# A change to a kernel

A Trainium2 kernel in raw Bass. Each change is traced through the code before it is run; then its result is given, and at the end why.

## The inputs

From the reference program:

~~~python
kernel_name = 'mk_cond_resid_d2_seqx_r8_9a8d7d'
~~~

The reference program's inputs, by name, type and shape:

~~~text
x: float32 [128, 32, 256]
itok_Bx257_0_4111: int32 [128, 257]
itok_B_37_3939: int32 [128]
itok_B_0_7: int32 [128]
fside_8xS_0: float32 [8, 32]
L0_cond_Wq: float32 [256, 256]
L0_cond_Wk: float32 [128, 256]
L0_cond_Wv: float32 [128, 256]
L0_cond_Wo: float32 [256, 256]
L0_cond_q_norm_scale: float32 [32]
L0_cond_k_norm_scale: float32 [32]
L0_cond_k_blocks: float32 [4112, 4, 16, 32]
L0_cond_v_blocks: float32 [4112, 4, 16, 32]
L1_cond_weights: float32 [8, 32, 32]
~~~

## The kernel

This version passes the check below. Parts that the changes do not touch are left out, as marked.

~~~python
from contextlib import ExitStack
import concourse.bass as bass
from concourse import mybir
ALU = mybir.AluOpType
ACT = mybir.ActivationFunctionType
AX = mybir.AxisListType.X
F32 = mybir.dt.float32
BF16 = mybir.dt.bfloat16
I32 = mybir.dt.int32
I16 = mybir.dt.int16
P = 128
B, T, D = 128, 32, 256
G, M, HD = 4, 2, 32
HALF = HD // 2
GH = G * HD
BLOCK = 16
NBLK = 257
CBLK = 16 * NBLK
WINDOW = 128
TILES = B * T // P
SEEN_AT = 7
BT = P // T
ROW = 2 * GH
PAIR = 2
NR = 80
WIN = PAIR * NR
NSUB = 8
NW = 3
JW = WINDOW // BLOCK + 3
RB = BLOCK // PAIR
RING = 8
LAG = 1
GT = 4
NGRP = TILES // GT
SCALE = float(D) ** -0.5
EPS = 1e-6
BIG = 2.0 ** 100
MISS = 131072.0
MAGIC = 12582912.0
INV2PI = 0.15915494309189535
TWO_PI = (6.28125, 0.00193500518798828125, 3.019915981956753e-07)
HALF_PI = 1.5707963267948966
PI_IN = 3.1415925
CONST_COLS = [("iota", NBLK), ("upos", WIN), ("inv", HALF), ("jwin", JW), ("tcol", 1), ("batch", 1), ("oprow", RB), ("eps", 1),
              ("ident", P), ("dmask", T), ("blk1", P), ("bdm", BT), ("earlier", 5 * P)]
CO = {}
NCONST = 0
for _name, _w in CONST_COLS:
    CO[_name] = (NCONST, NCONST + _w)
    NCONST += _w
def attention_kernel(nc, xT, x, table, p0, p0T, subj, wkvT, wqT, woT, qs, ks, cache, wsub, consts, sel4, out):
    blk_dram = nc.dram_tensor("block_scratch", [B, JW], F32, kind="Internal").ap()
    ws_dram = nc.dram_tensor("subject_scratch", [B, HD * (HD + 1)], F32, kind="Internal").ap()
    merged = nc.dram_tensor("merged_blocks", [B * NW * BLOCK, ROW], F32, kind="Internal").ap()
    mask_dram = nc.dram_tensor("mask_scratch", [TILES, T, BT, WIN], BF16, kind="Internal").ap()
    with ExitStack() as ctx:
        def sb(name, shape, dt=F32):
            return ctx.enter_context(nc.sbuf_tensor(name, shape, dt))
        def sem(name):
            return ctx.enter_context(nc.semaphore(name))
        bank = [ctx.enter_context(nc.psum_tensor(f"bank{i}", [P, 512], F32)) for i in range(8)]
        cst = sb("cst", [P, NCONST])
        sel4_sb = sb("sel4_sb", [BT, P])
        wkv = sb("wkv", [P, 2, 2 * GH])
        wq = sb("wq", [P, 2, 2 * GH])
        wo = sb("wo", [P, M, D])
        qs_sb = sb("qs_sb", [P, HD])
        ks_sb = sb("ks_sb", [P, HD])
        tab_i = sb("tab_i", [P, NBLK], I32)
# ... lines 70 to 112 left out
        minus_sn = ang
        ccss = {w: (sb(f"cc_{w}", [P, TILES, HD]), sb(f"ss_{w}", [P, TILES, HD])) for w in "kq"}
        mask = [sb(f"mask{i}", [P, BT, WIN], BF16) for i in range(2)]
        wsg = sb("wsg", [P, TILES, HD + 1])
        sq = sb("sq", [P, 2, GT * 2 * GH])
        ra = sb("ra", [P, 2, GT * 2 * GH])
        ssum = sb("ssum", [P, 2, GT * 8])
        rms = sb("rms", [P, 2, GT * 8])
        rin = sb("rin", [P, 2, GT * 8])
        nrm_rb = sb("nrm_rb", [P, 2, 2, GT * 2 * GH])
        nrm, rb = nrm_rb[:, 0, :, :], nrm_rb[:, 1, :, :]
        wall = ra[:, :, :].rearrange("p k n -> p (k n)")[:, 0:HD * (HD + 1)]
        qT = sb("qT", [P, TILES, M, P])
        kv_all = sb("kv_all", [P, RING, PAIR, 2, GH])
# ... lines 127 to 140 left out
        xin = [a[:, 0:D] for a in (tab, junk)]
        x1 = [nrm[:, i, 0:D] for i in range(2)]
        ob = [nrm[:, i, D:2 * D] for i in range(2)]
        wbd = [sb(f"wbd{i}", [P, BT, HD]) for i in range(2)]
        def c(name):
            return cst[:, CO[name][0]:CO[name][1]]
        ident = c("ident")
        cst_in = sem("cst_in")
# ... lines 149 to 153 left out
        wrow_in = sem("wrow_in")
        blk_in = [sem(f"blk_in{i}") for i in range(2)]
        blk_out = [sem(f"blk_out{w}") for w in range(NW)]
        subj_in = sem("subj_in")
        ws_got = sem("ws_got")
        ws_stored = sem("ws_stored")
        mask_out = sem("mask_out")
        mask_in = [sem(f"mask_in{i}") for i in range(2)]
# ... lines 162 to 174 left out
        dst_ps = sem("dst_ps")
        sidx_rdy = sem("sidx_rdy")
        bounds_rdy = sem("bounds_rdy")
        mrow_rdy = sem("mrow_rdy")
# ... lines 179 to 181 left out
        sin_done = sem("sin_done")
        rope_rdy = sem("rope_rdy")
        zeroed = sem("zeroed")
        proj_done = sem("proj_done")
        sq_done = sem("sq_done")
        ss_done = sem("ss_done")
        rms_done = sem("rms_done")
        rin_done = sem("rin_done")
        nrm_done = sem("nrm_done")
        vcopy = sem("vcopy")
        ra_done = sem("ra_done")
        rb_done = sem("rb_done")
        rope_done = sem("rope_done")
        qt_ps = sem("qt_ps")
        qt_done = sem("qt_done")
        scat = sem("scat")
        old_in = [sem(f"old_in{i}") for i in range(RING)]
        win_in = [sem(f"win_in{i}") for i in range(RING)]
        gcur_done = sem("gcur_done")
        pool_passed = sem("pool_passed")
        dve_passed = sem("dve_passed")
        kt_ps = sem("kt_ps")
        kt_done = sem("kt_done")
        s_done = sem("s_done")
        sm_done = sem("sm_done")
        exp_done = sem("exp_done")
        pt_ps = sem("pt_ps")
        pt_done = sem("pt_done")
        pv_done = sem("pv_done")
        rinv_done = sem("rinv_done")
        rdiag_done = sem("rdiag_done")
        r_done = sem("r_done")
        rbc_done = sem("rbc_done")
        on_done = sem("on_done")
        wo_done = sem("wo_done")
        x1_done = sem("x1_done")
        l1_done = sem("l1_done")
        ob_done = sem("ob_done")
        qbd_done = sem("qbd_done")
        wbd_done = sem("wbd_done")
        x_in = [sem(f"x_in{i}") for i in range(2)]
        o_out = [sem(f"o_out{i}") for i in range(2)]
        block = ctx.enter_context(nc.Block())
        NB1 = 2 * NGRP
        proj_bank = [(bank[a], bank[a + 1]) for a in (0, 2, 6)]
        def alone(eng, sem_):
            eng.sem_inc(sem_, 1)
        def runs(emit):
            def driver(eng):
                emit(0, True, False)
                with eng.Fori(1, B // 8 - 1) as it:
                    emit(it, False, False)
                emit(B // 8 - 1, False, True)
            return driver
        @block.sync
        def _(sp):
            sp.dma_start(tab_i[:, :], table).then_inc(idx_in, 16)
            sp.dma_start(p0_i[:, 0:1], p0.rearrange("(b o) -> b o", o=1)).then_inc(idx_in, 16)
            sp.dma_start(subj_i[:, :], subj.rearrange("(b o) -> b o", o=1)).then_inc(subj_in, 16)
            sp.dma_start(cst[:, :], consts).then_inc(cst_in, 16)
            def load_xt(grp):
                sp.dma_start(qT[:, grp * GT:(grp + 1) * GT, :, :], xT[:, grp * GT:(grp + 1) * GT, :, :]).then_inc(xt_in[grp], 16)
            load_xt(0)
            load_xt(1)
            sp.wait_ge(blk_rdy, 1)
            sp.dma_start(blk_dram, blkw[:, :]).then_inc(blk_stored, 16)
            sp.wait_ge(blk_stored, 16)
            sp.dma_start(wrow[:, :, :].rearrange("p b j -> p (b j)"),
                         blk_dram.rearrange("b j -> (b j)").partition_broadcast(P)).then_inc(wrow_in, 16)
            load_xt(2)
            sp.wait_ge(ws_got, 16)
            sp.dma_start(ws_dram, wall).then_inc(ws_stored, 16)
            sp.wait_ge(ws_stored, 16)
            for q in range(BT):
                sp.dma_start(wsg[q * HD:(q + 1) * HD, :, :],
                             ws_dram.rearrange("(i q) (c e) -> q c i e", q=BT, c=HD)[q]).then_inc(ws_in, 16)
            sp.wait_ge(blk_in[1], 16)
            load_xt(3)
            sp.wait_ge(blk_out[0], 16)
            load_xt(4)
            sp.wait_ge(blk_out[2], 16)
            for grp in range(5, NGRP):
                load_xt(grp)
            sp.wait_ge(mask_out, 16 * BT)
            def load_mask(tile, k):
                for g in range(G):
                    sp.dma_start(mask[k][g * T:(g + 1) * T, :, :].rearrange("t q w -> t (q w)"),
                                 mask_dram[bass.ds(tile, 1), :, :, :].rearrange("i t q w -> (i t) (q w)"))\
                        .then_inc(mask_in[k], 16)
            def load_x(tile, k):
                sp.dma_start(xin[k][:, :], x[bass.ts(tile, P), :]).then_inc(x_in[k], 16)
            def step(it, first, last_):
                for k in range(2):
                    tile = it * 2 + k
                    if not last_:
                        sp.wait_ge(sm_done, tile * 4 + 4)
                        load_mask(tile + 2, k)
                        sp.wait_ge(x1_done, tile + 1)
                        load_x(tile + 2, k)
                    sp.wait_ge(ob_done, tile + 1)
                    sp.dma_start(out[bass.ts(tile, P), :], ob[k][:, :]).then_inc(o_out[k], 16)
            for k in range(2):
                load_mask(k, k)
                load_x(k, k)
            runs(step)(sp)
            for k in range(2):
                sp.wait_ge(o_out[k], 16 * (TILES // 2))
        @block.gpsimd
        def _(pool):
            pool.wait_ge(subj_in, 16)
            pool.indirect_dma_start(wall, None, wsub, bass.IndirectOffsetOnAxis(ap=subj_i[:, :], axis=0),
                                    bounds_check=NSUB - 1, oob_is_err=False).then_inc(ws_got, 16)
            for i in range(2):
                pool.memset(qbd[i][:, :, :, :], 0.0).then_inc(zeroed, 1)
                pool.wait_ge(zeroed, 2 * i + 1)
                pool.memset(pT[i][64:P, :, :, :], 0.0).then_inc(zeroed, 1)
                pool.wait_ge(zeroed, 2 * i + 2)
            pool.memset(kv_all[64:P, :, :, :, :], 0.0).then_inc(zeroed, 1)
            pool.wait_ge(zeroed, 5)
            def fetch_blocks(i, w):
                pool.indirect_dma_start(blk_st[i], None, cache.rearrange("(r a) c -> r (a c)", a=BLOCK),
                                        bass.IndirectOffsetOnAxis(ap=blk_i[:, w:w + 1], axis=0),
                                        bounds_check=CBLK - 1, oob_is_err=False).then_inc(blk_in[i], 16)
            def store_blocks(i, w):
                pool.wait_ge(blk_in[i], 16)
                pool.dma_start(merged.rearrange("(b w o) c -> b w (o c)", w=NW, o=BLOCK)[:, w, :], blk_st[i])\
                    .then_inc(blk_out[w], 16)
            pool.wait_ge(blk_rdy, 1)
            fetch_blocks(0, 0)
            pool.wait_ge(wrow_in, 16)
            fetch_blocks(1, 2)
            store_blocks(0, 0)
            def tables(w, sc_):
                cc, ss = ccss[w]
                lo_b, hi_b = (sc_[:, h * HALF:(h + 1) * HALF].rearrange("p (o d) -> p o d", o=1)
                              .broadcast_to([P, TILES, HALF]) for h in range(2))
                pool.tensor_tensor(cc[:, :, 0:HALF], cs[:, :, :], lo_b, ALU.mult)
                pool.tensor_tensor(cc[:, :, HALF:HD], cs[:, :, :], hi_b, ALU.mult)
                pool.tensor_tensor(ss[:, :, 0:HALF], minus_sn[:, :, :], hi_b, ALU.mult)
                pool.tensor_tensor(ss[:, :, HALF:HD], sn[:, :, :], lo_b, ALU.mult).then_inc(rope_rdy, 1)
            pool.wait_ge(scales_rdy, 1)
            pool.wait_ge(sin_done, 3)
            tables("k", ks_sb)
            store_blocks(1, 2)
            store_blocks(1, 1)
            tables("q", qs_sb)
            def scatter(i):
                pool.indirect_dma_start(merged, bass.IndirectOffsetOnAxis(ap=sidx[:, i:i + 1], axis=0), kvn[:, i, :], None,
                                        bounds_check=B * NW * BLOCK - 1, oob_is_err=False).then_inc(scat, 16)
            def rope_a(grp, k, w, heads, cnt):
                pool.wait_ge(nrm_done, cnt + 1)
                n = GT * heads * HD
                a = nrm[:, k, 0:n].rearrange("p (t h d) -> p t h d", t=GT, h=heads)
                cc = ccss[w][0][:, bass.ts(grp, GT), :].rearrange("p t (o d) -> p t o d", o=1).broadcast_to([P, GT, heads, HD])
                pool.tensor_tensor(ra[:, k, 0:n].rearrange("p (t h d) -> p t h d", t=GT, h=heads), a, cc, ALU.mult)\
                    .then_inc(ra_done, 1)
            pool.wait_ge(rope_rdy, 2)
            pool.wait_ge(ws_stored, 16)
            sent = 0
            for grp in range(2 * NGRP):
                if grp >= 2:
                    pool.wait_ge(rope_done, grp - 1)
                if grp < NGRP:
                    rope_a(grp, grp % 2, "k", G, grp)
                else:
                    rope_a(grp - NGRP, grp % 2, "q", 2 * G, grp)
                if grp == 2:
                    for w in range(NW):
                        pool.wait_ge(blk_out[w], 16)
                    pool.wait_ge(sidx_rdy, 1)
                goal = 2 * (grp - 2) if 2 < grp <= NGRP else 12 + (5 * (grp - NGRP) + 1) // 2 if grp > NGRP else 0
                for i in range(sent, min(TILES, goal)):
                    if i % GT == 0:
                        pool.wait_ge(rope_done, i // GT + 1)
                        pool.wait_ge(vcopy, 2 * (i // GT) + 2)
                    scatter(i)
                sent = max(sent, goal)
            for i in range(sent, TILES):
                scatter(i)
            def gather_old(index, k):
                pool.indirect_dma_start(kv[k][0:NR, :, :, :].rearrange("p a b c -> p (a b c)"), None,
                                        cache.rearrange("(r a) c -> r (a c)", a=PAIR),
                                        bass.IndirectOffsetOnAxis(ap=index, axis=0),
                                        bounds_check=CBLK * RB - 1, oob_is_err=False).then_inc(old_in[k], 16)
            def gather_new(index, k):
                pool.indirect_dma_start(kv[k][0:NR, :, :, :].rearrange("p a b c -> p (a b c)"), None,
                                        merged.rearrange("(r a) c -> r (a c)", a=PAIR),
                                        bass.IndirectOffsetOnAxis(ap=index, axis=0),
                                        bounds_check=B * NW * RB - 1, oob_is_err=False).then_inc(win_in[k], 16)
            pool.wait_ge(gidx_rdy, 1)
            pool.wait_ge(zeroed, 5)
            for n in range(4):
                gather_old(gidx[:, 0, n:n + 1], n)
            pool.wait_ge(scat, 16 * TILES)
            for n in range(RING - LAG):
                pool.wait_ge(old_in[n], 16)
                gather_new(gidx[:, 1, n:n + 1], n)
                if n + 4 < RING:
                    gather_old(gidx[:, 0, n + 4:n + 5], n + 4)
            def step(it, first, last_):
                for k in range(2):
                    tile = it * 2 + k
                    if not last_:
                        pool.wait_ge(gcur_done, tile + 1)
                    for j in range(4):
                        if not last_:
                            pool.wait_ge(pv_done, tile * 4 + (j + 1))
                            alone(pool, pool_passed)
                            gather_old(gcur[k][:, 0, j:j + 1], 4 * k + j)
                        if last_ and (k == 1 or j >= LAG):
                            continue
                        kn, jn = (k, j - LAG) if j >= LAG else (1 - k, j + 4 - LAG)
                        pool.wait_ge(old_in[4 * kn + jn], 16 * (it + (1 if kn > k else 2)))
                        alone(pool, pool_passed)
                        gather_new(gidx[:, 1, 4 + jn:5 + jn] if first and kn > k else gcur[kn][:, 1, jn:jn + 1], 4 * kn + jn)
            runs(step)(pool)
        @block.scalar
        def _(act):
            act.dma_start(small_i[:, 0, :], p0T).then_inc(small_in, 16)
            act.dma_start(sel4_sb[:, :], sel4).then_inc(small_in, 16)
            act.dma_start(wkv[:, :, :], wkvT.rearrange("(c p) n -> p c n", p=P)).then_inc(w_in, 16)
            act.dma_start(wq[:, :, :], wqT.rearrange("(c p) n -> p c n", p=P)).then_inc(w_in, 16)
            act.dma_start(wo[:, :, :], woT.rearrange("(m p) n -> p m n", p=P)).then_inc(w_in, 16)
            act.dma_start(qs_sb[:, :], qs.partition_broadcast(P)).then_inc(w_in, 16)
            act.dma_start(ks_sb[:, :], ks.partition_broadcast(P)).then_inc(w_in, 16)
            u2 = c("upos").rearrange("p (e n) -> p e n", e=PAIR)
            NLOW = WINDOW // PAIR
            def masks(tiles):
                for i in tiles:
                    nc.scalar.activation(mrow[:, i, :, 0:NLOW], u2[:, :, 0:NLOW], ACT.Relu, bias=lo[:, i:i + 1], scale=-BIG)
                    nc.scalar.activation(mrow[:, i, :, NLOW:NR], u2[:, :, NLOW:NR], ACT.Relu, bias=hi[:, i:i + 1], scale=BIG)\
                        .then_inc(mrow_rdy, 1)
            def store_masks():
                act.wait_ge(mrow_rdy, TILES)
                for q in range(BT):
                    act.dma_start(mask_dram[:, :, q, :].rearrange("i t w -> t i w"),
                                  mrow[q * T:(q + 1) * T, :, :, :].rearrange("p i e n -> p i (e n)")).then_inc(mask_out, 16)
# ... lines 419 to 426 left out
            def root(grp_cnt, k, n):
                act.wait_ge(ss_done, grp_cnt + 1)
                nc.scalar.activation(rms[:, k, 0:n], ssum[:, k, 0:n], ACT.Sqrt, bias=c("eps"), scale=1.0 / HD)\
                    .then_inc(rms_done, 1)
            def squares(cnt):
                k = cnt % 2
                for h in range(2):
# ... lines 434 to 440 left out
                    if cnt == NGRP // 2 and h == 0:
                        act.wait_ge(blk_out[1], 16)
                        act.wait_ge(blk_out[2], 16)
                    if cnt < NGRP:
                        nc.scalar.activation(sq[:, k, h * 2 * GH:(h + 1) * 2 * GH].rearrange("p (t n) -> p t n", t=2),
                                             src[:, :, 0:GH], ACT.Square).then_inc(sq_done, 1)
                        nc.scalar.activation(kvn[:, slice(cnt * GT + 2 * h, cnt * GT + 2 * h + 2), GH:ROW], src[:, :, GH:2 * GH], ACT.Copy)\
                            .then_inc(vcopy, 1)
                    else:
                        nc.scalar.activation(sq[:, k, h * 4 * GH:(h + 1) * 4 * GH], ps[:, :], ACT.Square)\
                            .then_inc(sq_done, 1)
            def evac(grp):
                for h in range(2):
                    act.wait_ge(qt_ps, 2 * grp + h + 1)
                    nc.scalar.activation(qT[:, slice(grp * GT + 2 * h, grp * GT + 2 * h + 2), :, :].rearrange("p t m q -> p (t m q)"),
                                         bank[4 + h][:, :], ACT.Copy).then_inc(qt_done, 1)
# ... lines 457 to 459 left out
            for cnt in range(2 * NGRP):
# ... lines 461 to 464 left out
                elif cnt == 6:
                    store_masks()
                root(cnt, cnt % 2, GT * G if cnt < NGRP else GT * 2 * G)
                if cnt >= NGRP + 3:
                    evac(cnt - NGRP - 3)
            for grp in range(NGRP - 3, NGRP):
                evac(grp)
            def kt_evac(m, k):
                act.wait_ge(kt_ps, m + 1)
                nc.scalar.activation(kT[k][:, :, :].rearrange("p b (e n) -> p (b e) n", e=PAIR),
                                     bank[4][:, :].rearrange("p (b n) -> p b n", b=4)[:, :, 0:NR],
                                     ACT.Copy).then_inc(kt_done, 1)
            def make_qbd(tile, k):
                for g in range(G):
                    ins = nc.scalar.activation(qbd[k][g * HD:(g + 1) * HD, :, :, g * T:(g + 1) * T],
                                               qT[g * HD:(g + 1) * HD, bass.ds(tile, 1), :, :].rearrange(
                                                   "p o m (q t) -> p (o q) m t", q=BT), ACT.Copy, scale=-1.0)
                    if g == G - 1:
                        ins.then_inc(qbd_done, 1)
# ... lines 484 to 512 left out
        def _(dve):
            n_chain = [0]
            def link(ins):
                n_chain[0] += 1
                ins.then_inc(chain, 1)
                dve.wait_ge(chain, n_chain[0])
            V = nc.vector
# ... lines 520 to 531 left out
            dve.wait_ge(cst_in, 16)
            link(V.tensor_scalar(slot[:, :], c("jwin"), pra[:, 1:2], 0.0, ALU.add, ALU.max))
            link(V.tensor_scalar(slot[:, :], slot[:, :], float(NBLK - 1), None, ALU.min))
            for j in range(JW):
                link(V.scalar_tensor_tensor(junk[:, :], c("iota"), slot[:, j:j + 1], tab[:, :], ALU.is_equal, ALU.mult,
# ... lines 537 to 545 left out
            V.tensor_scalar(hi[:, :], hi[:, :], 128.0, -BIG, ALU.add, ALU.mult)
            link(V.tensor_tensor(nlo[:, :], nlo[:, :], nlo2[:, :], ALU.min))
            link(V.tensor_scalar(lo[:, :], nlo[:, :], -BIG, None, ALU.mult))
            dve.sem_inc(bounds_rdy, 1)
            pos_b = pos[:, :].rearrange("p (t o) -> p t o", o=1).broadcast_to([P, TILES, HALF])
            inv_b = c("inv").rearrange("p (o d) -> p o d", o=1).broadcast_to([P, TILES, HALF])
            link(V.tensor_tensor(ang[:, :, :], pos_b, inv_b, ALU.mult))
            def reduced(dest, shift):
                link(V.tensor_scalar(kk[:, :, :], ang[:, :, :], INV2PI, shift / (2 * 3.141592653589793), ALU.mult, ALU.add))
                link(V.tensor_scalar(kk[:, :, :], kk[:, :, :], MAGIC, None, ALU.add))
                link(V.tensor_scalar(kk[:, :, :], kk[:, :, :], MAGIC, None, ALU.subtract))
                link(V.scalar_tensor_tensor(dest[:, :, :], kk[:, :, :], -TWO_PI[0], ang[:, :, :], ALU.mult, ALU.add))
                link(V.scalar_tensor_tensor(dest[:, :, :], kk[:, :, :], -TWO_PI[1], dest[:, :, :], ALU.mult, ALU.add))
                link(V.scalar_tensor_tensor(dest[:, :, :], kk[:, :, :], -TWO_PI[2], dest[:, :, :], ALU.mult, ALU.add))
            reduced(red, 0.0)
            link(V.tensor_scalar(red[:, :, :], red[:, :, :], PI_IN, -PI_IN, ALU.min, ALU.max))
            dve.sem_inc(ang_rdy, 1)
            reduced(cs, HALF_PI)
            link(V.tensor_scalar(cs[:, :, :], cs[:, :, :], HALF_PI, PI_IN, ALU.add, ALU.min))
            V.tensor_scalar(kk[:, :, :], cs[:, :, :], -PI_IN, None, ALU.max).then_inc(ang_rdy, 1)
            dve.wait_ge(w_in, 80)
            for sc_ in (qs_sb, ks_sb):
# ... lines 568 to 582 left out
            for w in range(NW):
                ins = V.tensor_scalar(seen[:, w, :, :], wrow[:, :, :].rearrange("p b j -> p j b"),
                                      blkw[:, JW - NW + w:JW - NW + w + 1], None, ALU.is_equal)
            ins.then_inc(seen_rdy, 1)
            dve.wait_ge(lost_ps, 1)
            V.tensor_scalar(final[:, :], bank[5][:, 0:NW * (BLOCK + 1)].rearrange("p (w o) -> p w o", w=NW)[:, :, BLOCK], 0.0,
                            None, ALU.is_equal)
            link(V.tensor_scalar(lost[:, :, :].rearrange("p w o -> p (w o)"), bank[5][:, 0:NW * (BLOCK + 1)], 0.0, MISS,
                                 ALU.is_gt, ALU.mult))
            V.tensor_copy(names[:, :, 0], final[:, :])
            V.tensor_scalar(names[:, :, 1], final[:, :], c("batch"), None, ALU.mult)
            link(V.tensor_tensor(names[:, :, 2], final[:, :], c("iota")[:, 0:NW], ALU.mult))
            dve.sem_inc(names_rdy, 1)
            dve.wait_ge(found_ps, 1)
            link(V.tensor_copy(found[:, :, :].rearrange("p j a -> p (j a)"), bank[4][:, 128:128 + 3 * JW]))
            link(V.scalar_tensor_tensor(entry[:, :], found[:, :, 1], float(NW), found[:, :, 2], ALU.mult, ALU.add))
            V.tensor_scalar(first_row[:, 0, 0:NW], entry[:, JW - NW:JW], float(BLOCK), None, ALU.mult)
            link(V.tensor_tensor(dabs[:, :, :], lost[:, :, 0:BLOCK],
                                 c("iota")[:, 0:BLOCK].rearrange("p (w o) -> p w o", w=1).broadcast_to([P, NW, BLOCK]), ALU.add))
            link(V.tensor_tensor(dabs[:, :, :], dabs[:, :, :],
                                 first_row[:, 0, 0:NW].rearrange("p (w o) -> p w o", o=1).broadcast_to([P, NW, BLOCK]), ALU.add))
            da = dabs[:, :, :].rearrange("p w o -> p (w o)")
            link(V.tensor_scalar(dst_bt[:, :], da[:, 0:T], sel16[:, 0:1], None, ALU.mult))
            for v in range(1, BLOCK):
                ins = V.scalar_tensor_tensor(dst_bt[:, :], da[:, v:v + T], sel16[:, v:v + 1], dst_bt[:, :], ALU.mult, ALU.add)
                if v < BLOCK - 1:
                    link(ins)
            ins.then_inc(dst_rdy, 1)
            def gather_rows():
                V.tensor_scalar(first_row[:, 0, :], found[:, :, 0], MISS, None, ALU.mult)
                link(V.tensor_scalar(first_row[:, 1, :], found[:, :, 0], -MISS, MISS, ALU.mult, ALU.add))
                for s_, at in enumerate((blkw, entry)):
                    ins = V.scalar_tensor_tensor(first_row[:, s_, :], at[:, :], float(RB), first_row[:, s_, :], ALU.mult, ALU.add)
                link(ins)
                o_b = c("oprow").rearrange("p (o r) -> p o r", o=1).broadcast_to([P, JW, RB])
                for s_ in range(2):
                    ins = V.tensor_tensor(rows88[:, s_, :].rearrange("p (j o) -> p j o", j=JW),
                                          first_row[:, s_, :].rearrange("p (j o) -> p j o", o=1).broadcast_to([P, JW, RB]),
                                          o_b, ALU.add)
                link(ins)
                link(V.tensor_scalar(rows[:, :, :], rows88[:, :, 0:NR], sel9[:, 0:1], None, ALU.mult))
                for v in range(1, RB + 1):
                    ins = V.scalar_tensor_tensor(rows[:, :, :], rows88[:, :, v:v + NR], sel9[:, v:v + 1], rows[:, :, :],
                                                 ALU.mult, ALU.add)
                    if v < RB:
                        link(ins)
                ins.then_inc(rows_rdy, 1)
            def sizes(cnt):
                heads = G if cnt < NGRP else 2 * G
                return cnt % 2, "k" if cnt < NGRP else "q", heads, GT * heads * HD
            def sums(cnt):
                k, _, heads, n = sizes(cnt)
                dve.wait_ge(sq_done, 2 * cnt + 2)
                V.tensor_reduce(ssum[:, k, 0:GT * heads], sq[:, k, 0:n].rearrange("p (a d) -> p a d", d=HD), AX, ALU.add)\
                    .then_inc(ss_done, 1)
            def invert(cnt):
                k, _, heads, _ = sizes(cnt)
                dve.wait_ge(rms_done, cnt + 1)
                V.reciprocal(rin[:, k, 0:GT * heads], rms[:, k, 0:GT * heads]).then_inc(rin_done, 1)
            def norm(cnt):
                k, _, heads, n = sizes(cnt)
                dve.wait_ge(rin_done, cnt + 1)
                for h in range(2):
                    src = proj_bank[cnt % 3][h][:, :].rearrange("p (t a d) -> p t a d", t=2, d=HD)[:, :, 0:heads, :]
                    rv = rin[:, k, h * 2 * heads:(h + 1) * 2 * heads].rearrange("p (t a o) -> p t a o", t=2, o=1)\
                        .broadcast_to([P, 2, heads, HD])
                    ins = V.tensor_tensor(nrm[:, k, h * n // 2:(h + 1) * n // 2].rearrange("p (t a d) -> p t a d", t=2, d=HD),
                                          src, rv, ALU.mult)
                ins.then_inc(nrm_done, 1)
            def rope_b(cnt):
                k, w, heads, n = sizes(cnt)
                grp = cnt % NGRP
                if grp == 0:
                    dve.wait_ge(rope_rdy, 1 + cnt // NGRP)
                dve.wait_ge(nrm_done, cnt + 1)
                v4 = nrm[:, k, 0:n].rearrange("p (t a d) -> p t a d", t=GT, d=HD)
                o4 = rb[:, k, 0:n].rearrange("p (t a d) -> p t a d", t=GT, d=HD)
                ss = ccss[w][1][:, grp * GT:(grp + 1) * GT, :].rearrange("p t (o d) -> p t o d", o=1)
                for h in range(2):
                    ins = V.tensor_tensor(o4[:, :, :, h * HALF:(h + 1) * HALF], v4[:, :, :, (1 - h) * HALF:(2 - h) * HALF],
                                          ss[:, :, :, h * HALF:(h + 1) * HALF].broadcast_to([P, GT, heads, HALF]), ALU.mult)
                ins.then_inc(rb_done, 1)
            def roped(cnt):
                k, _, heads, n = sizes(cnt)
                grp = cnt % NGRP
                dve.wait_ge(rb_done, cnt + 1)
                dve.wait_ge(ra_done, cnt + 1)
                if cnt < NGRP:
                    dest = kvn[:, grp * GT:(grp + 1) * GT, 0:GH]
                else:
                    if grp >= 2:
                        dve.wait_ge(qt_ps, 2 * grp - 2)
                    dest = qr[:, k, :, :, :].rearrange("p t m q -> p t (m q)")
                V.tensor_tensor(dest, ra[:, k, 0:n].rearrange("p (t n) -> p t n", t=GT),
                                rb[:, k, 0:n].rearrange("p (t n) -> p t n", t=GT), ALU.add).then_inc(rope_done, 1)
            dve.wait_ge(blk_out[0], 16)
            sums(0)
            for cnt in range(2 * NGRP):
                invert(cnt)
                if cnt + 1 < 2 * NGRP:
                    sums(cnt + 1)
                norm(cnt)
                if cnt >= 1:
                    roped(cnt - 1)
                rope_b(cnt)
                if cnt == 0:
                    dve.wait_ge(dst_ps, 1)
                    V.tensor_copy(sidx[:, :], bank[5][:, 128:128 + TILES]).then_inc(sidx_rdy, 1)
                elif cnt == 4:
                    gather_rows()
                elif cnt == 8:
                    dve.wait_ge(rows_ps, 1)
                    V.tensor_copy(gidx[:, :, :].rearrange("p s b -> p (s b)"), bank[4][0:NR, 0:2 * B]).then_inc(gidx_rdy, 1)
            roped(2 * NGRP - 1)
            def pt_evac(n, k, free):
                dve.wait_ge(pt_ps, n + 1)
                if free is not None:
                    dve.wait_ge(pv_done, free)
                V.tensor_copy(pT[k][0:NR, :, :, :].rearrange("p e m q -> p (e m q)"), bank[2 + k][0:NR, :])\
                    .then_inc(pt_done, 1)
            def diag(tile, k):
                dve.wait_ge(exp_done, tile * 4 + 4)
                V.reciprocal(rinv[:, :], rsum[k][:, :]).then_inc(rinv_done, 1)
                dve.wait_ge(rinv_done, tile + 1)
                V.tensor_tensor(rdiag[:, :, :], c("dmask").rearrange("p (o t) -> p o t", o=1).broadcast_to([P, BT * M, T]),
                                rinv[:, :].rearrange("p (n o) -> p n o", o=1).broadcast_to([P, BT * M, T]), ALU.mult)\
                    .then_inc(rdiag_done, 1)
            def rbc_copy(tile):
                dve.wait_ge(pv_done, tile * 4 + 4)
                dve.wait_ge(r_done, tile + 1)
                V.tensor_copy(rbc[:, :, :].rearrange("p a t -> p (a t)"), bank[5][:, 256:512]).then_inc(rbc_done, 1)
            def normed(tile, k, wait_wo):
                rbc_copy(tile)
                dve.wait_ge(rbc_done, tile + 1)
                if wait_wo:
                    dve.wait_ge(wo_done, tile)
                V.tensor_tensor(oT[:, :, :, :].rearrange("p m b t -> p b m t"),
                                bank[5][:, 0:256].rearrange("p (b m t) -> p b m t", b=BT, m=M),
                                rbc[:, :, :].rearrange("p (b m) t -> p b m t", b=BT), ALU.mult).then_inc(on_done, 1)
            def residual(tile, k, it2):
                dve.wait_ge(wo_done, tile + 1)
                dve.wait_ge(x_in[k], it2)
                V.tensor_tensor(x1[k][:, :], bank[6][:, 0:D], xin[k][:, :], ALU.add).then_inc(x1_done, 1)
            def result(tile, k, stored):
                dve.wait_ge(l1_done, tile + 1)
                if stored is not None:
                    dve.wait_ge(o_out[k], stored)
                V.scalar_tensor_tensor(ob[k][:, :], bank[7][:, 0:D], wsg[:, bass.ds(tile, 1), HD:HD + 1].rearrange("p o d -> p (o d)"),
                                       x1[k][:, :], ALU.add, ALU.add).then_inc(ob_done, 1)
            def step(it, first, last_):
                for j in range(8):
                    n = it * 8 + j
                    b2 = j % 2
# ... lines 736 to 741 left out
                    for m in range(M):
                        ins = V.tensor_tensor_reduce(out=sm[b2][:, m, :], in0=bank[b2][:, m * WIN:(m + 1) * WIN],
                                                     in1=mask[j // 4][:, j % 4, :],
                                                     scale=SCALE, scalar=3.0e38, op0=ALU.add, op1=ALU.min,
                                                     accum_out=nmax[b2][:, m:m + 1])
                    ins.then_inc(sm_done, 1)
                    if j % 4 == 1 and not last_:
                        V.tensor_copy(gcur[j // 4][:, :, :], gidx[:, :, bass.ds(it * 8 + (4 * (j // 4) + RING), 4)])\
                            .then_inc(gcur_done, 1)
                    tl = it * 2 + (j // 4 - 1)
# ... lines 752 to 755 left out
                    if not (first and j == 0):
                        pt_evac(n - 1, (j - 1) % 2, None if first and j <= 2 else n - 2)
                    if not tail or j % 4 == 0:
                        continue
# ... lines 760 to 762 left out
                    elif j % 4 == 2:
                        residual(tl, tk, 16 * (it + 1) if j > 4 else 16 * it)
                    else:
                        result(tl, tk, None if first else (16 * it if j > 4 else 16 * (it - 1)) if not isinstance(it, int)
                               else max(0, 16 * it if j > 4 else 16 * (it - 1)) or None)
            def make_wbd(tile, k, used):
                if used:
                    dve.wait_ge(l1_done, tile - 1)
                w = wsg[:, bass.ds(tile, 1), 0:HD].broadcast_to([P, BT, HD])
                m = c("bdm").rearrange("p (q o) -> p q o", o=1).broadcast_to([P, BT, HD])
                V.tensor_tensor(wbd[k][:, :, :], w, m, ALU.mult).then_inc(wbd_done, 1)
            dve.wait_ge(zeroed, 5)
# ... lines 775 to 788 left out
        def _(pe):
# ... lines 790 to 794 left out
            def project(cnt):
                w = wkv if cnt < NGRP else wq
                pe.wait_ge(xt_in[cnt % NGRP], 16)
                if cnt >= 3:
                    pe.wait_ge(nrm_done, cnt - 2)
                    pe.wait_ge(vcopy, 2 * min(cnt - 2, NGRP))
                    pe.wait_ge(sq_done, 2 * (cnt - 2))
                for h in range(2):
# ... lines 803 to 808 left out
            def q_transposes(grp, k):
                pe.wait_ge(rope_done, NGRP + grp + 1)
                for h in range(2):
                    if grp >= 1:
                        pe.wait_ge(qt_done, 2 * grp - 1 + h)
                    for t2 in range(2):
                        for m in range(M):
                            ins = nc.tensor.transpose(bank[4 + h][:, (t2 * M + m) * P:(t2 * M + m + 1) * P],
                                                      qr[:, k, 2 * h + t2, m, :], ident)
                    ins.then_inc(qt_ps, 1)
# ... lines 819 to 849 left out
            def keys_t(slots, m, landed, free):
                if free is not None:
                    pe.wait_ge(kt_done, free)
                for i, s in enumerate(slots):
                    pe.wait_ge(win_in[s], landed)
                    for e in range(PAIR):
                        ins = nc.tensor.transpose(bank[4][:, (i * PAIR + e) * P:(i * PAIR + e + 1) * P],
                                                  kv[s][:, e, 0, :], ident)
                ins.then_inc(kt_ps, 1)
            def scores(j, n, tile, free):
                pe.wait_ge(kt_done, n_pair(n, j))
                pe.wait_ge(qbd_done, tile + 1)
                if free is not None:
                    pe.wait_ge(sm_done, free)
                for m in range(M):
                    ins = mm(bank[j % 2][:, m * WIN:(m + 1) * WIN], qbd[(j // 4) % 2][:, j % 4, m, :],
                             kT[(j // 2) % 2][:, j % 2, :], start=True, stop=True)
                ins.then_inc(s_done, 1)
            def n_pair(n, j):
                return n_pairs[0] + (j // 2 + 1)
            n_pairs = [0]
            def pv(j, free):
                k = j % 2
                if free is not None:
                    pe.wait_ge(on_done, free)
                for e in range(PAIR):
                    for g in range(G):
                        ins = mm(bank[5][g * HD:(g + 1) * HD, (j % 4) * 64:(j % 4) * 64 + 64],
                                 kv[j][:, e, 1, g * HD:(g + 1) * HD], pT[k][:, e, :, g * T:(g + 1) * T],
                                 start=(e == 0), stop=(e == PAIR - 1))
                ins.then_inc(pv_done, 1)
            def recips(tile, free):
                pe.wait_ge(rdiag_done, tile + 1)
                if free:
                    pe.wait_ge(on_done, tile)
                mm(bank[5][:, 256:512], c("blk1"), rdiag[:, :, :].rearrange("p a t -> p (a t)"),
                   start=True, stop=True).then_inc(r_done, 1)
            def out_proj(tile, free):
                pe.wait_ge(on_done, tile + 1)
                if free:
                    pe.wait_ge(x1_done, tile)
                for m in range(M):
                    ins = mm(bank[6][:, 0:D], oT[:, m, :, :].rearrange("p b t -> p (b t)"), wo[:, m, :],
                             start=(m == 0), stop=(m == M - 1))
                ins.then_inc(wo_done, 1)
            def subject(tile, k, free):
                pe.wait_ge(x1_done, tile + 1)
                pe.wait_ge(wbd_done, tile + 1)
                if free:
                    pe.wait_ge(ob_done, tile)
                mm(bank[7][:, 0:D], wbd[k][:, :, :].rearrange("p a b -> p (a b)"), x1[k][:, :],
                   start=True, stop=True).then_inc(l1_done, 1)
# ... lines 902 to 906 left out
            def step(it, first, last_):
                for j in range(8):
                    n = it * 8 + j
                    if j % 2 == 0 and not (last_ and j == 6):
                        m = it * 4 + (j // 2 + 1)
                        nx = 16 * (it + 1) if j < 6 else 16 * (it + 2)
                        keys_t(((j + 2) % 8, (j + 3) % 8), m, nx, m)
                    if not (last_ and j == 7):
                        n_pairs[0] = it * 4 if j < 7 else it * 4 + 4
                        scores((j + 1) % 8, n + 1, it * 2 + (j + 1) // 4, None if first and j < 1 else n)
                    pe.wait_ge(exp_done, n + 1)
                    if not (first and j < 2):
# ... lines 919 to 929 left out
                    if not (first and j == 0):
                        pe.wait_ge(pt_done, n)
                        pv((j - 1) % 8, tl + 1 if tail and j % 4 == 1 else None)
                    if tail and j % 4 == 1:
                        out_proj(tl, not (first and j == 5))
# ... lines 935 to 943 left out
def host_constants():
# ... lines 945 to 947 left out
    v["iota"] = np.tile(np.arange(NBLK), (P, 1))
    v["upos"] = np.tile((np.arange(PAIR)[:, None] + PAIR * np.arange(NR)[None, :]).ravel(), (P, 1))
    freq = np.float32(1) / np.power(np.float32(10000), np.arange(HALF, dtype=np.float32) / np.float32(HALF))
    v["inv"] = np.tile(freq, (P, 1))
    v["jwin"] = np.tile(np.arange(JW) - WINDOW // BLOCK, (P, 1))
    v["tcol"] = (p % T)[:, None]
    v["batch"] = p[:, None]
    v["oprow"] = np.tile(np.arange(RB), (P, 1))
# ... lines 956 to 962 left out
    sel4 = (np.arange(BT)[:, None] == (p // T)[None, :]).astype(np.float32)
    return np.ascontiguousarray(consts), sel4
def kernel(x, itok_Bx257_0_4111, itok_B_37_3939, itok_B_0_7, fside_8xS_0, L0_cond_Wq, L0_cond_Wk, L0_cond_Wv,
           L0_cond_Wo, L0_cond_q_norm_scale, L0_cond_k_norm_scale, L0_cond_k_blocks, L0_cond_v_blocks,
# ... lines 967 to 988 left out
    for name, v in ins.items():
        v = np.ascontiguousarray(v)
        arrays[f"in_{name}"] = v
        args.append(nc.dram_tensor(f"in_{name}", v.shape, mybir.dt.from_np(v.dtype), kind="ExternalInput").ap())
    out = nc.dram_tensor("out", (B * T, D), F32, kind="ExternalOutput").ap()
    attention_kernel(nc, *args, out)
    r = run(nc, [arrays], core_ids=[0])
    return r.results[0]["out"].reshape(B, T, D)
~~~

## The check

Each version is built for the chip and then run in the instruction-level simulator with its race detector on. The run must end, and the outputs must be finite and agree with the reference within bounds. A version can fail by a data race, a semaphore race, a deadlock, NaN or inf, wrong values, a read of memory that it has not written, or a refusal by the build. The simulator fills memory that was never written with NaN and refuses most reads of bytes that still belong to an earlier tile.

## Change 1, to the kernel above

~~~diff
--- before.py
+++ after.py
@@ -19,6 +19,7 @@
 WINDOW = 128
 TILES = B * T // P
 SEEN_AT = 7
+K_SCATTERS, Q_SCATTERS = 12, 5
 BT = P // T
 ROW = 2 * GH
 PAIR = 2
@@ -226,6 +227,19 @@
         proj_bank = [(bank[a], bank[a + 1]) for a in (0, 2, 6)]
         def alone(eng, sem_):
             eng.sem_inc(sem_, 1)
+        def sizes(cnt):
+            heads = G if cnt < NGRP else 2 * G
+            return cnt % 2, "k" if cnt < NGRP else "q", heads, GT * heads * HD, cnt % NGRP
+        def rope_a(eng, cnt):
+            k, w, heads, n, grp = sizes(cnt)
+            eng.wait_ge(nrm_done, cnt + 1)
+            if cnt >= 2:
+                eng.wait_ge(rope_done, cnt - 1)
+            a = nrm[:, k, 0:n].rearrange("p (t h d) -> p t h d", t=GT, h=heads)
+            cc = ccss[w][0][:, grp * GT:(grp + 1) * GT, :].rearrange("p t (o d) -> p t o d", o=1)\
+                .broadcast_to([P, GT, heads, HD])
+            eng.tensor_tensor(ra[:, k, 0:n].rearrange("p (t h d) -> p t h d", t=GT, h=heads), a, cc, ALU.mult)\
+                .then_inc(ra_done, 1)
         def runs(emit):
             def driver(eng):
                 emit(0, True, False)
@@ -249,18 +263,15 @@
             sp.dma_start(wrow[:, :, :].rearrange("p b j -> p (b j)"),
                          blk_dram.rearrange("b j -> (b j)").partition_broadcast(P)).then_inc(wrow_in, 16)
             load_xt(2)
+            load_xt(3)
             sp.wait_ge(ws_got, 16)
             sp.dma_start(ws_dram, wall).then_inc(ws_stored, 16)
             sp.wait_ge(ws_stored, 16)
             for q in range(BT):
                 sp.dma_start(wsg[q * HD:(q + 1) * HD, :, :],
                              ws_dram.rearrange("(i q) (c e) -> q c i e", q=BT, c=HD)[q]).then_inc(ws_in, 16)
-            sp.wait_ge(blk_in[1], 16)
-            load_xt(3)
             sp.wait_ge(blk_out[0], 16)
-            load_xt(4)
-            sp.wait_ge(blk_out[2], 16)
-            for grp in range(5, NGRP):
+            for grp in range(4, NGRP):
                 load_xt(grp)
             sp.wait_ge(mask_out, 16 * BT)
             def load_mask(tile, k):
@@ -326,37 +337,21 @@
             store_blocks(1, 1)
             tables("q", qs_sb)
             def scatter(i):
+                if i % GT == 0:
+                    pool.wait_ge(rope_done, i // GT + 1)
+                    pool.wait_ge(vcopy, 2 * (i // GT) + 2)
                 pool.indirect_dma_start(merged, bass.IndirectOffsetOnAxis(ap=sidx[:, i:i + 1], axis=0), kvn[:, i, :], None,
                                         bounds_check=B * NW * BLOCK - 1, oob_is_err=False).then_inc(scat, 16)
-            def rope_a(grp, k, w, heads, cnt):
-                pool.wait_ge(nrm_done, cnt + 1)
-                n = GT * heads * HD
-                a = nrm[:, k, 0:n].rearrange("p (t h d) -> p t h d", t=GT, h=heads)
-                cc = ccss[w][0][:, bass.ts(grp, GT), :].rearrange("p t (o d) -> p t o d", o=1).broadcast_to([P, GT, heads, HD])
-                pool.tensor_tensor(ra[:, k, 0:n].rearrange("p (t h d) -> p t h d", t=GT, h=heads), a, cc, ALU.mult)\
-                    .then_inc(ra_done, 1)
+            for w in range(NW):
+                pool.wait_ge(blk_out[w], 16)
+            pool.wait_ge(sidx_rdy, 1)
             pool.wait_ge(rope_rdy, 2)
-            pool.wait_ge(ws_stored, 16)
-            sent = 0
-            for grp in range(2 * NGRP):
-                if grp >= 2:
-                    pool.wait_ge(rope_done, grp - 1)
-                if grp < NGRP:
-                    rope_a(grp, grp % 2, "k", G, grp)
-                else:
-                    rope_a(grp - NGRP, grp % 2, "q", 2 * G, grp)
-                if grp == 2:
-                    for w in range(NW):
-                        pool.wait_ge(blk_out[w], 16)
-                    pool.wait_ge(sidx_rdy, 1)
-                goal = 2 * (grp - 2) if 2 < grp <= NGRP else 12 + (5 * (grp - NGRP) + 1) // 2 if grp > NGRP else 0
-                for i in range(sent, min(TILES, goal)):
-                    if i % GT == 0:
-                        pool.wait_ge(rope_done, i // GT + 1)
-                        pool.wait_ge(vcopy, 2 * (i // GT) + 2)
+            goals = [K_SCATTERS + Q_SCATTERS * grp // 2 for grp in range(NGRP)]
+            for grp, start in enumerate([0] + goals[:-1]):
+                for i in range(start, min(goals[grp], TILES)):
                     scatter(i)
-                sent = max(sent, goal)
-            for i in range(sent, TILES):
+                rope_a(pool, NGRP + grp)
+            for i in range(goals[-1], TILES):
                 scatter(i)
             def gather_old(index, k):
                 pool.indirect_dma_start(kv[k][0:NR, :, :, :].rearrange("p a b c -> p (a b c)"), None,
@@ -627,20 +622,17 @@
                     if v < RB:
                         link(ins)
                 ins.then_inc(rows_rdy, 1)
-            def sizes(cnt):
-                heads = G if cnt < NGRP else 2 * G
-                return cnt % 2, "k" if cnt < NGRP else "q", heads, GT * heads * HD
             def sums(cnt):
-                k, _, heads, n = sizes(cnt)
+                k, _, heads, n, grp = sizes(cnt)
                 dve.wait_ge(sq_done, 2 * cnt + 2)
                 V.tensor_reduce(ssum[:, k, 0:GT * heads], sq[:, k, 0:n].rearrange("p (a d) -> p a d", d=HD), AX, ALU.add)\
                     .then_inc(ss_done, 1)
             def invert(cnt):
-                k, _, heads, _ = sizes(cnt)
+                k, _, heads, _, _ = sizes(cnt)
                 dve.wait_ge(rms_done, cnt + 1)
                 V.reciprocal(rin[:, k, 0:GT * heads], rms[:, k, 0:GT * heads]).then_inc(rin_done, 1)
             def norm(cnt):
-                k, _, heads, n = sizes(cnt)
+                k, _, heads, n, grp = sizes(cnt)
                 dve.wait_ge(rin_done, cnt + 1)
                 for h in range(2):
                     src = proj_bank[cnt % 3][h][:, :].rearrange("p (t a d) -> p t a d", t=2, d=HD)[:, :, 0:heads, :]
@@ -650,8 +642,7 @@
                                           src, rv, ALU.mult)
                 ins.then_inc(nrm_done, 1)
             def rope_b(cnt):
-                k, w, heads, n = sizes(cnt)
-                grp = cnt % NGRP
+                k, w, heads, n, grp = sizes(cnt)
                 if grp == 0:
                     dve.wait_ge(rope_rdy, 1 + cnt // NGRP)
                 dve.wait_ge(nrm_done, cnt + 1)
@@ -663,8 +654,7 @@
                                           ss[:, :, :, h * HALF:(h + 1) * HALF].broadcast_to([P, GT, heads, HALF]), ALU.mult)
                 ins.then_inc(rb_done, 1)
             def roped(cnt):
-                k, _, heads, n = sizes(cnt)
-                grp = cnt % NGRP
+                k, _, heads, n, grp = sizes(cnt)
                 dve.wait_ge(rb_done, cnt + 1)
                 dve.wait_ge(ra_done, cnt + 1)
                 if cnt < NGRP:
@@ -684,7 +674,11 @@
                 norm(cnt)
                 if cnt >= 1:
                     roped(cnt - 1)
+                if cnt == 0:
+                    dve.wait_ge(ws_stored, 16)
                 rope_b(cnt)
+                if cnt < NGRP:
+                    rope_a(dve, cnt)
                 if cnt == 0:
                     dve.wait_ge(dst_ps, 1)
                     V.tensor_copy(sidx[:, :], bank[5][:, 128:128 + TILES]).then_inc(sidx_rdy, 1)
~~~

### Trace

1. The hunks in order:
- Constants `K_SCATTERS, Q_SCATTERS = 12, 5`.
- `sizes` (now five values) and `rope_a(eng, cnt)` move to the outer scope. They touch `nrm`, `ra`, `ccss`, `nrm_done`, `rope_done`, `ra_done`.
- Sync: `load_xt(3)` moves up, the waits on `blk_in[1]` and `blk_out[2]` go, and groups 4 to 7 load after `blk_out[0]`. This touches `qT` and `xt_in`.
- Pool: the key-side `rope_a` calls go, the waits on `blk_out[*]` and `sidx_rdy` move first, ahead of the one on `rope_rdy`, the `ws_stored` wait goes, and scatters follow `goals`.
- Vector: unpackings change, a `ws_stored` wait is added at cnt 0, and `rope_a(dve, cnt)` runs for cnt 0..7.

2. Names and operands. `sums`, `invert`, `norm`, `rope_b` and `roped` all unpack five values, and `grp` is `cnt % NGRP` as before. `rope_a` emits `eng.tensor_tensor(out, a, cc, ALU.mult)`, with fp32 SBUF operands all starting at partition 0. Key side: n = 4*4*32 = 512, and `a` is [P,4,4,32] against `cc` broadcast to the same shape. Query side: n = 1024, [P,4,8,32]. VectorE may read two SBUF inputs; both start in quadrant 0, so the Trainium skill's hang condition on two differing start quadrants does not apply.

3. Does `wall` still leave `ra` in time? `wall` is the first 32*33 = 1056 floats of the flattened 2048-float `ra`, so it covers slot 0 and 32 floats of slot 1. Its gather increments `ws_got`; sync waits on that, reads `wall`, and increments `ws_stored` on completion. The first write of `ra` is now VectorE's `rope_a(dve, 0)`, preceded on that queue by `dve.wait_ge(ws_stored, 16)`. Pool's first write, `rope_a(pool, 8)`, waits `nrm_done` 9, which VectorE raises after passing that wait. The removed Pool wait is replaced. Sync reaches the store after `blk_rdy`, which lies earlier than the group loop on VectorE (Pool's fetches and the scales precede it), so no cycle forms.

4. Who writes `cc` before VectorE reads it? `tables("k")` issues four Pool multiplies and increments `rope_rdy` only on the fourth; `cc` comes from the first two. `rope_b(0)` waits `rope_rdy` 1 and precedes `rope_a(dve, 0)`. Can multiply 1 still be running on some Q7 core? The skill says that an instruction completes when all eight cores are done, and each core takes instructions in strict FIFO. Every core has therefore finished its share of 1 and 2 before the fourth can complete. For queries, Pool waits `rope_rdy` 2 before its own reads of `cc_q`; this semaphore wait also covers any cross-core concern.

5. Key-side trips on VectorE:
- cnt 0: `norm(0)` raises `nrm_done` to 1, `rope_b(0)` raises `rb_done` to 1, `rope_a` waits `nrm_done` 1 and raises `ra_done` to 1, then `sidx` is copied.
- cnt 1: `norm(1)`, then `roped(0)` waits `rb_done` 1 and `ra_done` 1, both already issued; `rope_done` 1. `rope_a(1)` writes slot 1.
- cnt 2: `roped(1)` gives `rope_done` 2. `rope_a(2)` waits `rope_done >= 1`, so `roped(0)` has finished reading slot 0.
- cnt 7: `roped(6)` gives `rope_done` 7, `rope_a(7)` waits `rope_done` 6 and gives `ra_done` 8.
No wait here looks ahead on its own queue. `norm(2)` overwrites `nrm` slot 0 after `roped(0)` waited for both readers of it.

6. The handover of `ra_done`. Increments 1..8 come from VectorE, 9..16 from Pool. Could Pool's first increment arrive before VectorE's eighth and release `roped(7)` early? Pool's `rope_a(8)` waits `nrm_done >= 9`. That ninth increment sits on the second instruction of `norm(8)`, issued after `rope_a(7)`. VectorE is strict FIFO, and the passing code already relies on later completions covering earlier ones: `final` is written without an increment and covered by the `link` on `lost`. Under that order, increment 8 precedes `nrm_done` 9, which precedes Pool's increment. `roped(7)` waits 8 after `norm(8)` in the stream, and `roped(8)` waits 9, which only Pool can supply. Each threshold has one producer.

7. The data at the handover. `rope_a(pool, 8)` writes all 1024 floats of slot 0. The last reader was `roped(6)`, which makes `rope_done` 7; the wait is `rope_done >= 7`. `rope_a(pool, 9)` writes slot 1 after `rope_done >= 8`, that is `roped(7)`. The last, cnt 15, waits `nrm_done` 16 and `rope_done` 14. `roped(13)` runs in trip 14, so it is reachable. `norm(10)` overwrites `nrm` slot 0 after `roped(8)` waited `ra_done` 9, so Pool's read is over.

8. Scatters. `goals` = 12, 14, 17, 19, 22, 24, 27, 29. Starts are 0, 12, 14, 17, 19, 22, 24, 27, with 29..31 after the loop: every tile exactly once. i = 0 waits `rope_done` 1 and `vcopy` 2; i = 8 waits 3 and 6; i = 16, in trip 2, waits 5 and 10; i = 28, in trip 7, waits 8 and 16. The group check sits inside `scatter`, so tail tiles 29..31 are covered by the check at 28. `merged` receives the three block stores first, and all three `blk_out` waits now precede scatter 0. `sidx_rdy` also precedes it.

9. Can Pool's early waits close a cycle? Pool waits for `sidx_rdy`, raised by VectorE in trip 0 after `rope_b(0)`, which needs only `rope_rdy` 1, already issued by Pool. It also needs `dst_ps`, as before; PE's lines there are left out, but behind its early waits Pool now gives key groups nothing that PE or ScalarE could need. Before `rope_a(8)` Pool needs `rope_done` 3, which VectorE reaches in trip 3 without Pool. VectorE first needs a query product at `roped(8)` in trip 9. No cycle.

10. Sync's earlier `qT` loads. Might `blk_st` lie in `qT`? Its definition is left out. ScalarE waits `blk_out[1]` and `[2]` exactly before tile 16 of `kvn`, and each staging buffer is 16*256 = 4096 floats, half of `kvn`; that places `blk_st[1]` there. The older code also loaded groups 5..7 without waiting for `blk_out[1]`, whose store still reads `blk_st[1]`, so an alias would have raced already. `blk_out[2]` also implied `sin_done` 3; `cs`, `sn` and `ang` are still read by `tables("q")` after that point, so they cannot lie in groups 5..7 either. `red` or `kk` in `qT` is not excluded by a printed line, though `ang` is declared before `qT`. For group 3, the older wait implied `wrow_in` and the first fetch; group 2 never had it. These waits read as pacing.

11. Does `kvn` lose protection? `roped(4)` writes tiles 16..19 in trip 5 after `sq_done` from cnt 4, whose ScalarE code waited both `blk_out[1]` and `[2]`. `roped(0)` follows VectorE's own wait on `blk_out[0]`. Pool's removed pacing was not part of either chain. The final gathers still wait `gidx_rdy`, `zeroed` and `scat` 512.

12. Weighing. No fault appears on the printed lines. The riskiest new access is Pool's first write of `ra` with the shared `ra_done`; it is closed by `wait_ge(nrm_done, cnt + 1)` and `wait_ge(rope_done, cnt - 1)` in `rope_a`. Residual risk lies in unseen aliases of `qT` and in how strictly the detector treats a semaphore raised by two engines in turn. The forecast is a pass.

Verdict before the run: it passes the check (chance of passing: 86 in 100).

### Result

The version passed the check.

## Why change 1 passed

A near version failed with a data race:

~~~text
RaceCondition: Single-core race (core 0)
READ(cc_q) without proper synchronization with prior op WRITE(cc_q) which is Pool instruction #21, but this READ is only synchronized with Pool instructions through #18.
Prior Instruction I-220 :  PL TensorTensor out=[dt.float32@cc_q_set:[[1024, 128], [32, 32], [1, 16]]] in=[dt.float32@trig_set+2048:[[2560, 128], [1, 512]], dt.float32@qs_sb_set:[[32, 128], [0, 32], [1, 16]]] op=AluOpType.mult 
[cut]
~~~

From that version to this one:

~~~diff
--- before.py
+++ after.py
@@ -346,4 +346,5 @@
                 pool.wait_ge(blk_out[w], 16)
             pool.wait_ge(sidx_rdy, 1)
+            pool.wait_ge(rope_rdy, 2)
             goals = [K_SCATTERS + Q_SCATTERS * grp // 2 for grp in range(NGRP)]
             for grp, start in enumerate([0] + goals[:-1]):
~~~

The easiest place to break was Pool's own read of `cc_q`. `tables("q", qs_sb)` issues four Pool multiplies, and only the last increments `rope_rdy`; `rope_a(pool, NGRP + grp)` later reads `cc_q` on Pool. The new Pool block keeps `pool.wait_ge(rope_rdy, 2)` before the first of these reads.

The near version lacks exactly that line, and its message names a write of `cc_q`, Pool instruction #21, as unordered with a later READ(cc_q). The message cuts off the reader; it is likely `rope_a(pool, 8)`. Its other waits do not help. `nrm_done` 9 comes from `norm(8)`, which VectorE issues before `rope_b(8)` waits `rope_rdy` 2, so it carries only `rope_rdy` 1, the end of `tables("k")`. That likely is the #18 of the message.

The rule comes from the message: Pool program order does not count as ordering. The skill page warns only of a Pool read of partitions that a different core wrote. Both accesses here start at partition 0, so each core reads what it wrote. A chip failure of the near version is not run and does not follow from that page.

The other handovers hold: VectorE waits `ws_stored` before its first write of `ra`, and `nrm_done` 9 puts Pool's first `ra_done` increment after VectorE's eighth.

The trace in hindsight. The forecast was right. Step 4 decided it, with "Pool waits `rope_rdy` 2 before its own reads of `cc_q`"; the near run shows that this line is needed. Step 12 ranked the `ra_done` handover as riskiest instead, which the near run does not test. The recounts agree: 1056 of 2048 floats for `wall`, goals 12, 14, 17, 19, 22, 24, 27, 29, `rope_done` 7 before `rope_a(pool, 8)`, `scat` 512. Step 10 rested on left-out definitions when it placed `blk_st` and the `qT` neighbours, and step 9 on left-out PE lines. The pass settles for the checker the alias doubt and the doubt over two engines raising `ra_done` in turn.

To carry over. When Pool work is regrouped, check that every Pool read of a table written by Pool still follows a wait on the writer's semaphore. Beyond that engine's own earlier compute, a wait on an increment that sits on another engine's compute instruction carries only what that engine had waited for, directly or through others, when it issued that instruction.
